# A change to a kernel

A Trainium2 kernel in raw Bass. Each change is traced through the code before it is run; then its result is given, and at the end why.

## The inputs

The reference program's inputs, by name, type and shape:

~~~text
x: float32 [4, 256, 256]
ctx_2048: float32 [4, 1601, 256]
mask_BxSx4224_bf0: bool [4, 256, 528]
L0_attn_w_qkv: float32 [768, 256]
L0_attn_w_out: float32 [256, 256]
L0_xattn_wq: float32 [256, 256]
L0_xattn_wk: float32 [256, 256]
L0_xattn_wv: float32 [256, 256]
L0_xattn_wo: float32 [256, 256]
L0_ffn_w_gate: float32 [1024, 256]
L0_ffn_w_up: float32 [1024, 256]
L0_ffn_w_down: float32 [256, 1024]
L1_attn_Wq: float32 [256, 2048]
L1_attn_Wkvc: float32 [256, 64]
L1_attn_Wkdec: float32 [64, 512]
L1_attn_Wvdec: float32 [64, 512]
L1_attn_Wqrope: float32 [256, 1024]
L1_attn_Wkrope: float32 [64, 256]
L1_attn_Wo: float32 [3072, 256]
L1_xattn_Wq: float32 [256, 256]
L1_xattn_Wg: float32 [256, 256]
L1_xattn_bg: float32 [256]
L1_xattn_Wkv: float32 [512, 256]
L1_xattn_Wo: float32 [256, 256]
L1_ffn_w_gate: float32 [256, 8]
L1_ffn_w1: float32 [8, 256, 512]
L1_ffn_w3: float32 [8, 256, 512]
L1_ffn_w2: float32 [8, 512, 256]
~~~

## The kernel

This version passes the check below. Parts that the changes do not touch are left out, as marked.

~~~python
import numpy as np
import concourse.bass as bass
from concourse import mybir
from contextlib import ExitStack
F32 = mybir.dt.float32
F32R = mybir.dt.float32r
BF16 = mybir.dt.bfloat16
U32 = mybir.dt.uint32
I32 = mybir.dt.int32
ACT = mybir.ActivationFunctionType
ALU = mybir.AluOpType
AX = mybir.AxisListType.X
P = 128
B, S, E = 4, 256, 256
KT = E // P
TPB = S // P
NT = B * TPB
# ... lines 18 to 36 left out
H1, KV1, HD, RD, LAT = 16, 4, 128, 64, 64
RH = RD // 2
SC1 = float(HD + RD) ** -0.5
PAIRS = H1 // 2
Z_EPS = 1e-6
DX = 16
HT = P // DX
NE, TOPK, FI = 8, 2, 512
CAP = 30.0
FM = FI // P
TOKENS = B * S
# ... lines 48 to 55 stand in the diff
def constants():
    c = np.zeros((P, C_N), np.float32)
    c[:, C_ID:C_ID + P] = np.eye(P)
    q, k = np.arange(P)[:, None], np.arange(P)[None, :]
    d0 = q - k
    d1 = (q % WIN) + WIN - k
    c[:, C_WMASK:C_WMASK + P] = np.where((d0 >= 0) & (d0 <= WIN), 0, NEG)
    c[:, C_WMASK + P:C_WMASK + 2 * P] = np.where((d1 >= 0) & (d1 <= WIN), 0, NEG)
    c[:, C_BLK:C_BLK + P] = (q // D0) == (k // D0)
    c[:, C_HM:C_HM + 8] = (np.arange(P)[:, None] // D0) == np.arange(8)[None, :]
    c[:, C_TRI:C_TRI + NE * NE] = (np.arange(NE)[None, :] < np.arange(NE)[:, None]).reshape(1, -1)
# ... lines 67 to 72 stand in the diff
    c[:, C_SIN:C_SIN + H1 * RH] = np.sin(ang).reshape(1, -1)
    return c
def causal_bias():
    d = np.where(np.arange(P)[:, None] >= np.arange(P)[None, :], 0, NEG)
    return np.concatenate([d, np.zeros((P, P)), d], 1).astype(np.float32)
def build(nc, d, xs, ys, out):
    with ExitStack() as ctx:
        def sb(name, shape, dt=F32):
            return ctx.enter_context(nc.sbuf_tensor(name, shape, dt))
# ... lines 82 to 92 left out
            def cut(self, *shape, dt=F32):
                n = int(np.prod(shape))
                words = -(-n // 2) if dt == BF16 else n
                assert self.at + words <= self.words, (self.at, words, self.words)
                v = arena[:, self.base + self.at:self.base + self.at + words]
                self.at += words
                if dt != F32:
                    v = v.bitcast(dt)
                names = " ".join("abcd"[:len(shape)])
                if len(shape) == 1:
                    return v
                return v.rearrange(f"p ({names}) -> p {names}", **dict(zip("abcd", shape)))
        PS = [ctx.enter_context(nc.psum_tensor(f"bank{i}", [P, 512], F32)) for i in range(8)]
        cst = sb("cst", [P, C_N])
        ident = cst[:, C_ID:C_ID + P]
        blk = cst[:, C_BLK:C_BLK + P]
        hmask = cst[:, C_HM:C_HM + 8]
        tri = cst[:, C_TRI:C_TRI + NE * NE].rearrange("p (a b) -> p a b", a=NE)
        ident16 = sb("ident16", [P, P], BF16)
        cbias = sb("cbias", [P, 3 * P], BF16)
# ... lines 113 to 119 stand in the diff
        mv = sb("mv", [P, 4, 2])
        rstd = sb("rstd", [P, 4])
        w_qkv = sb("w_qkv", [P, KT, 3 * E])
        w_x0 = sb("w_x0", [P, 4, KT, E])
        w_x1_split, = same_place(w_x1_split=5 * KT * E)
# ... lines 125 to 143 left out
        U2, U1, U3 = Region(0, N2), Region(N2, N1), Region(N2 + N1, N3)
        ctxT, ctxR = [None, None], [None, None]
        for n in (LO, HI):
            U1.start(n * SLOT)
            ctxT[n] = U1.cut(KT, CTX)
            ctxR[n] = U1.cut(CB, E + 2)
        U1.start(SLOT)
        vpad = U1.cut(2, 3, H0 * D0P)
# ... lines 152 to 158 stand in the diff
        w_qT = U1.cut(H1, E)
        w_qr_at = U1.at
        w_qr = U1.cut(KT, H1, RD)
        w_rot = U1.cut(H1, RH)
        U1.start(KT * H1 * P + PAIRS * E)
        w_qh = U1.cut(KT, H1, P)
        U1.start(w_qr_at)
        dx = [U1.cut(2, KT, S), U1.cut(2, KT, S)]
        w_f32 = U2.cut(3, 2 * FF)
        U2.start(0)
        w_oh = U2.cut(H1, E)
# ... lines 170 to 209 left out
        late = Region(NE * EXP_W, N2 + N1 + N3 - NE * EXP_W)
        eq = late.cut(2, 512)
        qf = late.cut(2, KT, S)
        eat = late.cut(2, KT, S)
        eav = late.cut(2, TPB, E)
        late.start(9984 - (NE * EXP_W - N2 - N1))
# ... lines 216 to 222 stand in the diff
        hT = late.cut(FM, P)
        yt = late.cut(2, E)
        late.start(router_at)
        rt = late.cut(NT, NE)
        rt2 = late.cut(NT, NE)
        wgt = late.cut(NT, NE)
        slots = late.cut(NT, NE)
        rtop = late.cut(NT)
        rsm = late.cut(NT)
        rsi = late.cut(NT)
        shi = late.cut(NT)
        ssm = late.cut(NT)
        w_lo, w_hi = late.cut(NT), late.cut(NT)
        rcmp = late.cut(TPB, NE, NE)
        rcm2 = late.cut(TPB, NE, NE)
        kept16 = late.cut(NT, NE, dt=BF16)
# ... lines 239 to 245 stand in the diff
        eskip = late.cut(NE)
        tcmp = late.cut(TILES, NE)
        tab = late.cut(2, TILES)
        table = late.cut(2, TILES, dt=I32)
        y_lo = arena[:, 0:NT * E].rearrange("p (t e) -> p t e", t=NT)
        y_hi = arena[:, NT * E:2 * NT * E].rearrange("p (t e) -> p t e", t=NT)
# ... lines 252 to 262 left out
        names = """ld_const ld_x ld_xrow ld_attn0 ld_x0 ld_x1 ld_ctxT ld_ctxR ld_ffn ld_lat ld_cbias ld_wq ld_wo ld_out
            const_set ln_var ln_rstd ln_done xT_raw xT_done
            a_q a_k0 a_k1v0 a_v12 a_q_sb a_k0_sb a_k1_sb a_v_sb a_s a_max a_exp a_rinv a_norm
            a_pt a_pt_even a_pt_odd a_o a_o_sb a_y ld_rest ld_wo0
            b_q b_k b_v hi_part lo_part c_Thi c_Tlo c_Rhi c_Rlo wk_split b_s b_max b_exp b_t b_pt_hi b_pt b_o b_o_sb b_ot b_ot_sb b_y
            x_k x_exp x_kf x_kf_hi x_kf_lo x_m1 x_m1_sb x_m1T x_m1T_sb x_kv x_kvbd
            w_abs w_sum w_scale w_round w_tern
            f_sc f_fac f_round f_q f_qT f_qT_sb f_gu f_sig f_h f_hsc f_hround f_hq f_hqT f_hqT_sb f_y
# ... lines 271 to 277 stand in the diff
        G = {n: sem(n) for n in names}
        y_got = ("y_got01", "y_got23", "y_got45", "y_got67")
        def r32(a):
            if a.dtype == F32R:
# ... lines 282 to 285 left out
            else:
                at -= N2
                t, rows = U1_split, N1
                if at % (N2 + N1 + N3) >= N1:
# ... lines 290 to 295 stand in the diff
        def _(sp):
            def load(dst, src, s):
                sp.dma_start(dst, src).then_inc(G[s], 16)
            load(xT[:, :, 0:S], d["xT"][:, :, 0:S], "ld_x")
            load(w_qkv[:, :, :], d["w_qkv"], "ld_attn0")
            load(cst[:, :], d["cst"], "ld_const")
            load(xT[:, :, S:B * S], d["xT"][:, :, S:B * S], "ld_rest")
            load(w_o0, d["w_o0"], "ld_wo0")
            load(x_row[:, :, :], d["x"].rearrange("(t p) e -> p t e", p=P), "ld_xrow")
            for n in range(4):
                load(w_x0[:, n, :, :], d[f"w_x0_{n}"], "ld_x0")
            def load_ctxT(b):
                load(ctxT[LO], d["ctxT"][b], "ld_ctxT")
            def load_ctxR(b):
                src = d["ctx"][b]
                load(ctxR[LO][:, 0:CB - 1, 0:E], src[0:(CB - 1) * P, :].rearrange("(t p) e -> p t e", p=P), "ld_ctxR")
                load(ctxR[LO][0:CLAST, CB - 1, 0:E], src[(CB - 1) * P:CTX, :], "ld_ctxR")
            load_ctxT(0)
            load_ctxR(0)
            for n in range(5):
                load(w_x1[:, n, :, :], d[f"w_x1_{n}"], "ld_x1")
            load(bg[:, :], d["bg"], "ld_x1")
            for n in range(3):
                load(w_f32[:, n, :], d[f"w_f{n}"], "ld_ffn")
            sp.wait_ge(G["const_set"], 6)
# ... lines 321 to 327 stand in the diff
            load(w_kd[:, :, :], d["w_kd"], "ld_lat")
            load(w_vd[:, :, :], d["w_vd"], "ld_lat")
            load(w_rt[:, :, :], d["w_rt"], "ld_lat")
            for b in range(1, B):
                sp.wait_ge(G["b_s"], 4 * TPB * b)
                sp.wait_ge(G["x_k"], CP * b)
                load_ctxT(b)
                sp.wait_ge(G["b_o"], TPB * b)
                sp.wait_ge(G["x_m1"], CP * b)
                load_ctxR(b)
            sp.wait_ge(G["w_tern"], 3)
            load(w_oh, d["w_oh"], "ld_wo")
            sp.wait_ge(G["b_o"], 2 * B)
            load(w_qT, d["w_qT"], "ld_wq")
            load(w_qr, d["w_qr"], "ld_wq")
            for n in range(NE):
                if n == 0:
                    sp.wait_ge(G["d_w"], NT)
                if (n + 1) * EXP_W > N2 >= n * EXP_W:
                    sp.wait_ge(G["d_y"], NT)
                    sp.wait_ge(G["d_o"], B * PAIRS)
                load(w_all[:, n, :], d["w_exp"][:, n, :], "ld_exp")
# ... lines 350 to 379 stand in the diff
            sp.wait_ge(G["ld_out"], 16 * NT)
        @block.gpsimd
        def _(pool):
            g = nc.gpsimd
            g.memset(vpad, 0.0).then_inc(G["const_set"], 1)
            g.memset(ones[:, :], 1.0).then_inc(G["const_set"], 1)
            g.memset(magic[:, :], MAGIC).then_inc(G["const_set"], 1)
            g.memset(mhalf[:, :], -0.5).then_inc(G["const_set"], 1)
            pool.wait_ge(G["const_set"], 2)
            g.tensor_scalar(r32(ctxR[LO][:, :, E:E + 2]), ones[:, 0:2 * CB].rearrange("p (t c) -> p t c", t=CB), 0.0, None, ALU.mult).then_inc(G["const_set"], 1)
            g.memset(zeros, 0.0).then_inc(G["const_set"], 1)
            pool.wait_ge(G["ld_const"], 16)
            g.tensor_copy(ident16[:, :], ident).then_inc(G["const_set"], 1)
            g.tensor_copy(wmask16, cst[:, C_WMASK:C_WMASK + 2 * P].rearrange("p (t k) -> p t k", t=2)).then_inc(G["const_set"], 1)
            pool.dma_start(cbias[:, :], d["cbias"]).then_inc(G["ld_cbias"], 16)
            steps = [0]
            def rstd_of(n):
                s = n % 4
                pool.wait_ge(G["ln_var"], n + 1)
                g.tensor_scalar(rstd[:, s:s + 1], mv[:, s, 1:2], LN_EPS, None, ALU.add).then_inc(G["pool_step"], 1)
# ... lines 400 to 402 left out
            for n in range(FILLS * B + 8):
                b, i = divmod(n, FILLS)
                if n < FILLS * B:
                    pool.wait_ge(G["a_rinv"], n + 1)
                    g.tensor_tensor(sm[:, n % 4, :, :], sm[:, n % 4, :, :],
                                    rinv[:, n % 8, :].unsqueeze(2).broadcast_to([P, 4, P]), ALU.mult).then_inc(G["a_norm"], 1)
                if i == 5 and b > 0:
                    for t in range(TPB):
                        rstd_of(2 * (b - 1) + t)
# ... lines 412 to 417 stand in the diff
                for n in range(CP * b, CP * (b + 1)):
                    words = 2 * E if n % CP < CP - 1 else E
                    pool.wait_ge(G["x_kf_hi"], n + 1)
                    low, high = r32(kf_lo[:, n % 3, 0:words]), r32(kf_hi[:, n % 2, 0:words])
                    g.tensor_tensor(low, kf_lo[:, n % 3, 0:words], high.bitcast(F32), ALU.subtract).then_inc(G["x_kf_lo"], 1)
                rstd_of(NT + 2 * b)
            rstd_of(2 * NT - 1)
            def rotate(dst, src, parts, heads, half):
                cos = cst[0:parts, C_COS:C_COS + heads * RH].rearrange("p (h r) -> p h r", h=heads)
                sin = cst[0:parts, C_SIN:C_SIN + heads * RH].rearrange("p (h r) -> p h r", h=heads)
                x1, x2 = src[:, :, 0:RH], src[:, :, RH:RD]
                o1, o2 = dst[:, :, 0:RH], dst[:, :, RH:RD]
                t = w_rot[0:parts, 0:heads, :]
                o, a1, b1, op = ((o1, x1, x2, ALU.subtract), (o2, x2, x1, ALU.add))[half]
# ... lines 432 to 445 left out
            def norm_p(p):
                for h in (2 * p, 2 * p + 1):
                    pool.wait_ge(G["d_rinv"], h + 1)
                    for j, (a, z) in enumerate(((0, 1), (1, 3))):
                        g.tensor_scalar(dp[:, h % 6, a:z, :], dp[:, h % 6, a:z, :], dri[:, h % 8, j:j + 1], 1.0,
                                        ALU.mult, ALU.mult).then_inc(G["d_norm"], 1)
# ... lines 452 to 459 left out
                rstd_of(3 * NT + 2 * (B - 1) + t)
            for b in range(B + 2):
                if b < B:
                    for t in range(TPB):
# ... lines 464 to 480 stand in the diff
        def _(act):
            a = nc.scalar
            act.wait_ge(G["const_set"], 8)
            def xT_copy(stage, b):
                n = stage * B + b
                act.wait_ge(G["xT_raw"], n + 1)
                a.activation(xT[:, :, b * S:(b + 1) * S], PS_xT[stage][:, :].rearrange("p (k t) -> p k t", k=KT),
                             ACT.Copy).then_inc(G["xT_done"], 1)
            def a_query(b):
                act.wait_ge(G["a_q"], b + 1)
                a.activation(qT[:, b % 2, :, :], PS[5][:, :].rearrange("p (k t) -> p k t", k=KT), ACT.Copy,
                             scale=float(D0) ** -0.5).then_inc(G["a_q_sb"], 1)
# ... lines 493 to 684 left out
            act.wait_ge(G["xT_done"], B + 1)
# ... lines 686 to 692 left out
            act.wait_ge(G["xT_done"], 2 * B)
            d_split_w(1)
            d_keys(0, 1)
            NP = B * PAIRS
            for p in range(NP + 4):
# ... lines 698 to 715 left out
                if 3 <= p < NP + 3:
                    act.wait_ge(G["d_o"], p - 2)
                    a.activation(doT[:, (p - 3) % DO_RING, :], PS[6][:, 0:S], ACT.Copy).then_inc(G["d_o_sb"], 1)
# ... lines 719 to 732 left out
            def r_tanh(b):
                act.wait_ge(G["r_log"], b + 1)
                a.activation(rt[:, 2 * b:2 * b + 2, :], PS[7][:, 0:TPB * NE].rearrange("p (t e) -> p t e", t=TPB), ACT.Tanh,
                             scale=1.0 / CAP).then_inc(G["r_act"], 1)
            def r_exp(b):
                act.wait_ge(G["r_v"], b + 1)
                a.activation(rt[:, 2 * b:2 * b + 2, :], rt2[:, 2 * b:2 * b + 2, :], ACT.Exp, scale=CAP).then_inc(G["r_exp"], 1)
            for b in range(B - 1):
                e_gate(b)
# ... lines 742 to 755 stand in the diff
                    act.wait_ge(G[f"m_st{slot}"], used)
                a.activation(yt[:, slot, :], PS[4][:, 0:E], ACT.Copy).then_inc(G["m_y_sb"], 1)
            def m_tokens(i, slot):
                act.wait_ge(G["m_xT"], i + 1)
                a.activation(xgT[:, slot, :, :], PS[5][:, 0:KT * P].rearrange("p (k t) -> p k t", k=KT),
                             ACT.Copy).then_inc(G["m_xT_sb"], 1)
            def m_step(i, h, slot, first=False, last=False, used=True):
                act.wait_ge(G["m_g"], i + 1)
                if not first:
                    act.wait_ge(G["m_h"], i)
                a.activation(sa, PS[0][:, :], ACT.Silu).then_inc(G["m_silu"], 1)
                if not last:
                    m_tokens(i + 1, 1 - slot)
                if not first:
                    m_rows(i - 1, 1 - slot, (h if slot else h - 1) * 16 if used else None)
# ... lines 771 to 781 left out
        def _(dve):
            v = nc.vector
            steps = [0]
            def link(ins):
                ins.then_inc(G["dve_step"], 1)
                steps[0] += 1
                dve.wait_ge(G["dve_step"], steps[0])
# ... lines 789 to 793 left out
            def ln_end(n):
                s, t = n % 4, n % NT
                dve.wait_ge(G["ln_rstd"], n + 1)
                v.tensor_scalar(x_row[:, t, :], res[:, s, :], mv[:, s, 0:1], rstd[:, s:s + 1], ALU.subtract,
                                ALU.mult).then_inc(G["ln_done"], 1)
            def add_rows(bank, at, t):
                return lambda o: v.tensor_tensor(o, PS[bank][:, at:at + E], x_row[:, t, :], ALU.add)
            dve.wait_ge(G["const_set"], 8)
            def a_keys0(b, g):
                dve.wait_ge(G["a_k0"], b + 1)
                v.tensor_tensor(kmask[:, b % 2, 0, 4 * g:4 * g + 4, :], PS[6][:, 0:S].unsqueeze(1).broadcast_to([P, 4, S]),
                                hmask[:, 4 * g:4 * g + 4].unsqueeze(2).broadcast_to([P, 4, S]), ALU.mult).then_inc(G["a_k0_sb"], 1)
# ... lines 806 to 830 left out
            def lo(out, src, high, s):
                v.tensor_tensor(r32(out), src, r32(high).bitcast(F32), ALU.subtract).then_inc(G[s], 1)
# ... lines 833 to 863 left out
            def b_out(u):
                dve.wait_ge(G["b_o"], u + 1)
                v.tensor_scalar(xo, PS[7][:, 0:E], bsum[:, 5:6], None, ALU.mult).then_inc(G["b_o_sb"], 1)
# ... lines 867 to 872 left out
            def f_quant(t):
                dve.wait_ge(G["f_round"], t + 1)
                v.tensor_scalar(fq[:, t, :], fr, MAGIC, QMAX, ALU.subtract, ALU.min).then_inc(G["f_q"], 1)
            def f_factors(a, z):
                dve.wait_ge(G["f_sc"], z)
                v.tensor_tensor(fs[:, a:z, 3:5], fs[:, a:z, 1:2].broadcast_to([P, z - a, 2]),
                                wsc[:, 0:2].unsqueeze(1).broadcast_to([P, z - a, 2]), ALU.mult).then_inc(G["f_fac"], 1)
# ... lines 880 to 886 left out
            def b_split_qk(b):
                dve.wait_ge(G["hi_part"], 3 * b + 1)
                v.scalar_tensor_tensor(out=r32(xq[LO]), in0=PS[0][:, :].rearrange("p (k t) -> p k t", k=KT), scalar=float(E) ** -0.5,
                                       in1=r32(xq[HI]).bitcast(F32), op0=ALU.mult, op1=ALU.subtract).then_inc(G["lo_part"], 1)
# ... lines 891 to 901 left out
            for b in range(B):
# ... lines 903 to 908 left out
                for c in range(CP):
# ... lines 910 to 914 left out
                    v.scalar_tensor_tensor(out=k1, in0=PS[KBANKS[c % 4]][:, 0:words], scalar=0.0,
                                           in1=k1, op0=ALU.max, op1=ALU.add).then_inc(G["x_kf"], 1)
# ... lines 917 to 934 left out
                for k in range(KT):
                    v.tensor_scalar(kvd[:, b, k, P:P + HT], hmask, m1[:, k, E:E + 1], None, ALU.mult).then_inc(G["dve_step"], 1)
                    steps[0] += 1
                v.tensor_tensor(kvd[:, b, :, 0:P], PS[6][:, 0:KT * P].rearrange("p (k e) -> p k e", k=KT),
                                blk.unsqueeze(1).broadcast_to([P, KT, P]), ALU.mult).then_inc(G["x_kvbd"], 1)
# ... lines 940 to 958 left out
            def f_hidden(t):
                j, i = t % 2, t
                for c in range(2):
                    dve.wait_ge(G["f_sig"], 2 * t + c + 1)
                    dve.wait_ge(G["f_gu"], 4 * t + 2 * c + 2)
                    v.tensor_tensor(hh[:, j, c * 512:(c + 1) * 512], sg[:, c, :], PS[2 + 2 * c][:, :], ALU.mult).then_inc(G["f_h"], 1)
# ... lines 965 to 969 left out
                v.tensor_tensor(fh[:, j, 3:4], fh[:, j, 2:3], fs[:, i, 4:5], ALU.mult).then_inc(G["f_hsc"], 1)
                v.tensor_tensor(fh[:, j, 4:5], fh[:, j, 1:2], wsc[:, 2:3], ALU.mult).then_inc(G["dve_step"], 1)
                steps[0] += 1
            def f_hidden_quant(t):
                j = t % 2
                dve.wait_ge(G["f_hround"], t + 1)
                v.tensor_scalar(hq[:, j, :], hr, MAGIC, QMAX, ALU.subtract, ALU.min).then_inc(G["f_hq"], 1)
# ... lines 977 to 1018 left out
            NP = B * PAIRS
# ... lines 1020 to 1044 left out
                        ln_end(3 * NT + 2 * (b - 1) + t)
            d_ln(NT - 2)
            d_ln(NT - 1)
            for t in range(TPB):
                ln_end(3 * NT + 2 * (B - 1) + t)
# ... lines 1050 to 1058 stand in the diff
                link(v.tensor_reduce(rtop[:, at], rt[:, at, :], AX, ALU.max))
                v.tensor_tensor(rt2[:, at, :], rt[:, at, :], each(rtop, at), ALU.subtract).then_inc(G["r_v"], 1)
            def each(x, at):
                return x[:, at].unsqueeze(2).broadcast_to([P, TPB, NE])
            def r_choose(b):
                at = slice(2 * b, 2 * b + 2)
                dve.wait_ge(G["r_exp"], b + 1)
                link(v.tensor_reduce(rsm[:, at], rt[:, at, :], AX, ALU.add))
                link(v.reciprocal(rsi[:, at], rsm[:, at]))
                link(v.tensor_tensor(wgt[:, at, :], rt[:, at, :], each(rsi, at), ALU.mult))
                other = wgt[:, at, :].unsqueeze(2).broadcast_to([P, TPB, NE, NE])
                own = wgt[:, at, :].unsqueeze(3).broadcast_to([P, TPB, NE, NE])
                link(v.tensor_tensor(rcm2, other, own, ALU.is_equal))
                link(v.tensor_tensor(rcm2, rcm2, tri.unsqueeze(1).broadcast_to([P, TPB, NE, NE]), ALU.mult))
                link(v.tensor_tensor(rcmp, other, own, ALU.is_gt))
                link(v.tensor_tensor(rcmp, rcmp, rcm2, ALU.add))
                link(v.tensor_reduce(rt2[:, at, :], rcmp, AX, ALU.add))
                link(v.tensor_scalar(rt2[:, at, :], rt2[:, at, :], float(TOPK), None, ALU.is_lt))
                v.tensor_copy(kept16[:, at, :], rt2[:, at, :]).then_inc(G["r_kept"], 1)
                link(v.tensor_tensor(wgt[:, at, :], wgt[:, at, :], rt2[:, at, :], ALU.mult))
            def r_place(b):
                at = slice(2 * b, 2 * b + 2)
                dve.wait_ge(G["r_count"], b + 1)
                first = cst[:, C_EROW:C_EROW + NE].unsqueeze(1).broadcast_to([P, TPB, NE])
                link(v.tensor_tensor(slots[:, at, :], PS[7][:, TPB * NE:2 * TPB * NE].rearrange("p (t e) -> p t e", t=TPB),
                                     first, ALU.add))
                link(v.tensor_tensor(slots[:, at, :], slots[:, at, :], rt2[:, at, :], ALU.mult))
                pair_rows(tok_rows, at, "r_rows")
# ... lines 1087 to 1094 left out
            v.tensor_scalar(before16, cbias[:, 0:P], 0.0, None, ALU.is_lt).then_inc(G["r_set"], 1)
            v.tensor_copy(ones16, ones[:, :]).then_inc(G["r_set"], 1)
            def e_ln(b):
                dve.wait_ge(G["e_y"], b + 1)
                for t in range(TPB):
                    ln_begin(4 * NT + 2 * b + t, add_rows(3, t * E, 2 * b + t))
            def e_features(b):
# ... lines 1102 to 1104 left out
                v.scalar_tensor_tensor(out=qf[:, s, :, :].rearrange("p k t -> p (k t)"), in0=PS[4 + s][:, :], scalar=0.0,
                                       in1=eq[:, s, :], op0=ALU.max, op1=ALU.add).then_inc(G["e_qf"], 1)
            def e_divide(b):
                dve.wait_ge(G["e_nd"], 2 * b + 2)
                parts = lambda t: PS[t][:, 0:KT * (P + HT)].rearrange("p (f c) -> p f c", f=KT)
                for t in range(TPB):
                    ins = v.tensor_scalar(eri[:, t, :].rearrange("p (f h) -> p f h", f=KT), parts(t)[:, :, P:P + HT],
                                          Z_EPS, None, ALU.add)
# ... lines 1113 to 1117 left out
                for t in range(TPB):
                    v.tensor_tensor(eav[:, b % 2, t, :].rearrange("p (f h d) -> p f h d", f=KT, h=HT),
                                    parts(t)[:, :, 0:P].rearrange("p f (h d) -> p f h d", h=HT),
                                    eri[:, t, :].rearrange("p (f h) -> p f h", f=KT).unsqueeze(3).broadcast_to([P, KT, HT, DX]),
                                    ALU.mult).then_inc(G["e_av"], 1)
            def e_gated(b):
                dve.wait_ge(G["e_avT"], b + 1)
# ... lines 1125 to 1135 stand in the diff
                    e_gated(b)
# ... lines 1137 to 1148 stand in the diff
            link(v.tensor_tensor(ecmp, count.unsqueeze(2).broadcast_to([P, NE, NE]),
                                 thr.unsqueeze(1).broadcast_to([P, NE, NE]), ALU.is_gt))
            link(v.tensor_reduce(etiles, ecmp, AX, ALU.add))
            link(v.tensor_tensor(ecm2, tri, etiles.unsqueeze(1).broadcast_to([P, NE, NE]), ALU.mult))
            link(v.tensor_reduce(eends, ecm2, AX, ALU.add))
            link(v.tensor_tensor(eends, eends, etiles, ALU.add))
            link(v.tensor_scalar(eskip, etiles, -float(P), float(TOKENS), ALU.mult, ALU.add))
            link(v.tensor_tensor(tcmp, tile_no.unsqueeze(2).broadcast_to([P, TILES, NE]),
                                 eends.unsqueeze(1).broadcast_to([P, TILES, NE]), ALU.is_ge))
            link(v.tensor_reduce(tab[:, 0, :], tcmp, AX, ALU.add))
            link(v.tensor_tensor(tcmp, tcmp, eskip.unsqueeze(1).broadcast_to([P, TILES, NE]), ALU.mult))
            link(v.tensor_reduce(tab[:, 1, :], tcmp, AX, ALU.add))
            link(v.scalar_tensor_tensor(out=tab[:, 1, :], in0=tile_no, scalar=float(P), in1=tab[:, 1, :], op0=ALU.mult, op1=ALU.add))
# ... lines 1162 to 1173 stand in the diff
                v.tensor_tensor(hs, sa, PS[1][:, :], ALU.mult).then_inc(G["m_h"], 1)
            def m_hiddenT(i):
                dve.wait_ge(G["m_hT"], i + 1)
                v.tensor_copy(hT, PS[2][:, :].rearrange("p (m t) -> p m t", m=FM)).then_inc(G["m_hT_sb"], 1)
            m_hidden(0)
            with dve.Fori(0, TILES - 1) as i:
                m_hiddenT(i)
                m_hidden(i + 1)
# ... lines 1182 to 1188 stand in the diff
                                                  op0=ALU.mult, op1=ALU.add)
                return add
            for t in range(NT + 1):
                if t < NT:
                    ln_begin(5 * NT + t, add_experts(t))
# ... lines 1194 to 1196 left out
        def _(pe):
# ... lines 1198 to 1203 left out
            def to_xT(stage, b):
                pe.wait_ge(G["ln_done"], (0, 2, 3, 4)[stage] * NT + 2 * b + 2)
                for k in range(KT):
                    for t in range(TPB):
                        ins = mm(PS_xT[stage][:, k * S + t * P:k * S + (t + 1) * P], x_row[:, 2 * b + t, k * P:(k + 1) * P],
                                 ident, is_transpose=True)
                ins.then_inc(G["xT_raw"], 1)
            pe.wait_ge(G["const_set"], 8)
# ... lines 1212 to 1274 left out
            def a_project_out(b):
# ... lines 1276 to 1279 left out
                else:
                    pe.wait_ge(G["xT_done"], b)
                last = H0 * D0P // P - 1
# ... lines 1283 to 1324 left out
            def b_project_qk(b):
                seq = lambda k: xT[:, k, b * S:(b + 1) * S]
                pe.wait_ge(G["xT_done"], b + 1)
# ... lines 1328 to 1403 left out
            def x_keys(b):
                wk = lambda k: [w_x1[:, 0, k, :], wk_hi[:, k, :]]
                def key_fill(c):
                    if c < 2:
                        if b > 0:
                            pe.wait_ge(G["b_pt"], 8 * b)
                        else:
                            pe.wait_ge(*((G["xT_done"], B) if c else (G["a_pt_odd"], FILLS * B // 2)))
# ... lines 1412 to 1457 left out
            def f_transpose(b):
# ... lines 1459 to 1461 left out
                else:
                    pe.wait_ge(*((G["f_qT_sb"], b) if b < 3 else (G["xT_done"], B + b - 2)))
# ... lines 1464 to 1482 left out
            pe.wait_ge(G["const_set"], 9)
# ... lines 1484 to 1547 left out
            def d_latent(b):
                seq = lambda k: xT[:, k, b * S:(b + 1) * S]
                pe.wait_ge(G["xT_done"], B + b + 1)
# ... lines 1551 to 1581 left out
            def d_query(p):
                b, q = divmod(p, PAIRS)
                pe.wait_ge(G["xT_done"], B + b + 1)
                if p == 0:
                    pe.wait_ge(G["f_sig"], 2 * NT)
                elif p == 1:
                    pe.wait_ge(G["xT_done"], 2 * B)
# ... lines 1589 to 1600 left out
            pe.wait_ge(G["xT_done"], 2 * B - 1)
# ... lines 1602 to 1627 left out
            def d_values(p):
# ... lines 1629 to 1632 left out
                else:
                    pe.wait_ge(G["d_o_sb"], p)
# ... lines 1635 to 1639 left out
            def d_out(t):
                b = t // TPB
                pe.wait_ge(G["d_o_sb"], PAIRS * (b + 1))
                if t % TPB == 0 and b > 0:
                    pe.wait_ge(G["xT_done"], 2 * B + b)
# ... lines 1645 to 1651 left out
            NP = B * PAIRS
# ... lines 1653 to 1676 left out
            def e_feature_rows(bank, b, n, s):
                pe.wait_ge(G["xT_done"], 2 * B + b + 1)
# ... lines 1679 to 1682 left out
            def e_gate(b):
                if b == 0:
                    pe.wait_ge(G["d_q_sb"], NP)
                elif b == 2:
                    pe.wait_ge(G["d_exp"], 4 * NP)
                e_feature_rows(b, b, 3, "e_g")
            def e_query(b):
                pe.wait_ge(*((G["e_qf"], b - 1) if b >= 2 else (G["d_t_sb"], 2 * NP)))
# ... lines 1691 to 1705 left out
            def e_out(b):
                pe.wait_ge(G["e_at"], b + 1)
                pe.wait_ge(*((G["ln_var"], 4 * NT + 2 * b) if b else (G["e_sig"], 8)))
                for t in range(TPB):
                    ins = project(PS[3][:, t * E:(t + 1) * E], lambda k: eat[:, b % 2, k, t * P:(t + 1) * P], lambda k: w_x1[:, 4, k, :])
                ins.then_inc(G["e_y"], 1)
            def r_logits(b):
                pe.wait_ge(G["xT_done"], 3 * B + b + 1)
                if b > 1:
                    pe.wait_ge(G["r_rows"], 2 * (b - 1))
                for t in range(TPB):
                    ins = project(PS[7][:, t * NE:(t + 1) * NE], lambda k: xT[:, k, b * S + t * P:b * S + (t + 1) * P],
                                  lambda k: w_rt[:, k, :])
                ins.then_inc(G["r_log"], 1)
            def r_count(b):
                pe.wait_ge(G["r_kept"], b + 1)
                if b + 1 < B:
                    pe.wait_ge(G["r_act"], b + 2)
                if b > 0:
                    pe.wait_ge(G["r_rows"], 2 * b)
                else:
                    pe.wait_ge(G["r_set"], 2)
                for t in range(2 * b, 2 * b + 2):
                    at = TPB * NE + t % 2 * NE
                    o = PS[7][:, at:at + NE]
                    for u in range(t):
                        mm(o, ones16, kept16[:, u, :], start=u == 0, stop=False)
                    ins = mm(o, before16, kept16[:, t, :], start=t == 0)
                if b == B - 1:
                    at = 2 * TPB * NE
                    for t in range(NT):
                        ins = mm(PS[7][:, at:at + NE], ones16, kept16[:, t, :], start=t == 0, stop=t == NT - 1)
                ins.then_inc(G["r_count"], 1)
            for b in range(B - 1):
                e_gate(b)
            pe.wait_ge(G["ln_var"], 4 * NT)
# ... lines 1742 to 1760 stand in the diff
                pe.wait_ge(G[f"m_x{slot}"], count)
                for k in range(KT):
                    ins = mm(PS[5][:, k * P:(k + 1) * P], xg[:, slot, k * P:(k + 1) * P], ident, is_transpose=True)
                ins.then_inc(G["m_xT"], 1)
            def m_half(n, e, slot, s):
                ins = project(PS[n][:, :], lambda k: xgT[:, slot, k, :],
                              lambda k: w_all[:, bass.ds(e, 1), (n * KT + k) * FI:(n * KT + k + 1) * FI])
# ... lines 1768 to 1773 left out
            def m_down(i, e, free=True):
                pe.wait_ge(G["m_hT_sb"], i + 1)
                if free:
                    pe.wait_ge(G["m_y_sb"], i)
# ... lines 1778 to 1781 left out
            def m_step(i, h, slot, first=False, last=False, free=True):
                e = expert(i)
                pe.wait_ge(G["m_xT_sb"], i + 1)
                m_half(0, e, slot, "m_g")
                if not first:
                    m_hiddenT(i - 1)
                if not last:
                    m_tokens(1 - slot, (h + (2 if slot else 1)) * 16)
                m_half(1, e, slot, "m_u")
                if not first:
                    m_down(i - 1, expert(i - 1), free)
            pe.wait_ge(G["ld_exp"], 16 * NE)
            pe.wait_ge(G["r_table"], 1)
# ... lines 1795 to 1807 left out
def kernel(**inputs):
# ... lines 1809 to 1828 left out
    a["eye4"] = np.ascontiguousarray(np.broadcast_to(np.eye(LAT, dtype=np.float32)[:, None], (LAT, KV1, LAT)))
    halves = lambda w, h: w.reshape(-1, h, RH, 2).transpose(0, 1, 3, 2).reshape(-1, h, RD)
    a["w_kr"] = np.ascontiguousarray(halves(i["L1_attn_Wkrope"], KV1))
    a["w_kd"] = np.ascontiguousarray(i["L1_attn_Wkdec"].reshape(LAT, KV1, HD).transpose(2, 1, 0))
    a["w_vd"] = np.ascontiguousarray(i["L1_attn_Wvdec"].reshape(LAT, KV1, HD).transpose(2, 1, 0))
    a["w_rt"] = pack(i["L1_ffn_w_gate"])
    a["w_qT"] = np.ascontiguousarray(i["L1_attn_Wq"].reshape(E, H1, HD).transpose(2, 1, 0))
    a["w_qr"] = np.ascontiguousarray(halves(i["L1_attn_Wqrope"], H1).reshape(KT, P, H1, RD).transpose(1, 0, 2, 3))
    a["w_oh"] = np.ascontiguousarray(i["L1_attn_Wo"].reshape(H1, HD + RD, E)[:, :HD].transpose(1, 0, 2))
    per = lambda w: w.reshape(NE, -1, P, w.shape[2]).transpose(2, 0, 1, 3).reshape(P, NE, -1)
    a["w_exp"] = np.concatenate([per(i[f"L1_ffn_w{n}"]) for n in (1, 3, 2)], axis=2)
# ... lines 1840 to 1847 stand in the diff
~~~

## The check

Each version is built for the chip and then run in the instruction-level simulator with its race detector on. The run must end, and the outputs must be finite and agree with the reference within bounds. A version can fail by a data race, a semaphore race, a deadlock, NaN or inf, wrong values, a read of memory that it has not written, or a refusal by the build. The simulator fills memory that was never written with NaN and refuses most reads of bytes that still belong to an earlier tile.

## Change 1, to the kernel above

~~~diff
--- before.py
+++ after.py
@@ -48,8 +48,8 @@
 TILES = TOKENS * TOPK // P + NE - 1
 ROWS = NE * TOKENS + (TILES - TOKENS * TOPK // P) * P
 EXP_W = 2 * KT * FI + FM * E
-C_ID, C_WMASK, C_BLK, C_HM, C_TRI, C_COS, C_SIN, C_THR, C_EROW, C_TILE, C_N = (
-    int(n) for n in np.cumsum([0, P, 2 * P, P, 8, NE * NE, H1 * RH, H1 * RH, NE, NE, TILES]))
+C_ID, C_WMASK, C_BLK, C_HM, C_TRI, C_COS, C_SIN, C_THR, C_EROW, C_TILE, C_TOK, C_N = (
+    int(n) for n in np.cumsum([0, P, 2 * P, P, 8, NE * NE, H1 * RH, H1 * RH, NE, NE, TILES, TOPK * NT]))
 NEG = -1e30
 LO, HI = 0, 1
 KBANKS = (4, 5, 0, 1)
@@ -67,6 +67,8 @@
     c[:, C_THR:C_THR + NE] = P * np.arange(NE)
     c[:, C_EROW:C_EROW + NE] = TOKENS * np.arange(NE) + 1
     c[:, C_TILE:C_TILE + TILES] = np.arange(TILES)
+    c[:, C_TOK:C_TOK + NT] = 1 + P * np.arange(NT)[None, :] + np.arange(P)[:, None]
+    c[:, C_TOK + NT:C_TOK + 2 * NT] = TOKENS
     freqs = (1.0 / np.float32(10000.0) ** (np.arange(0, RD, 2, dtype=np.float32) / np.float32(RD))).astype(np.float32)
     ang = np.outer(np.arange(H1, dtype=np.float32), freqs).astype(np.float32)
     c[:, C_COS:C_COS + H1 * RH] = np.cos(ang).reshape(1, -1)
@@ -113,7 +115,8 @@
         ones = sb("ones", [P, P])
         magic = sb("magic", [P, 1])
         mhalf = sb("mhalf", [P, 1])
-        x_row = sb("x_row", [P, NT, E])
+        x_ids = sb("x_ids", [P, NT, E + 2])
+        x_row = x_ids[:, :, 0:E]
         xT = sb("xT", [P, KT, B * S])
         res = sb("res", [P, 4, E])
         stats = sb("stats", [P, 4, 6])
@@ -152,7 +155,7 @@
         w_o0 = U1.cut(H0 * D0P // P, E)
         oT = U1.cut(H0 * D0P // P, S)
         wmask16 = U1.cut(2, P, dt=BF16)
-        zeros = U1.cut(E)
+        zeros = U1.cut(E + 2)
         U1.start(0)
         w_qe = U1.cut(KT, H1, P)
         w_vo = U1.cut(PAIRS, E)
@@ -216,7 +219,7 @@
         gate = late.cut(B, KT, S)
         router_at = late.at
         late.start(0)
-        xg = late.cut(2, E)
+        xg = late.cut(2, E + 2)
         xgT = late.cut(2, KT, P)
         sa = late.cut(FI)
         hs = late.cut(FI)
@@ -239,7 +242,7 @@
         before16 = late.cut(P, dt=BF16)
         ones16 = late.cut(P, dt=BF16)
         tok_rows = late.cut(2, NT, dt=U32)
-        out_rows = late.cut(2, NT, dt=U32)
+        y_ids = late.cut(2, dt=U32)
         chosen = late.cut(NT, NE)
         etiles = late.cut(NE)
         eends = late.cut(NE)
@@ -271,7 +274,7 @@
             d_w d_w_sb d_c d_c_sb d_k d_k_sb d_rot d_q d_q_sb d_s d_max d_exp d_rinv d_norm
             d_t d_t_sb d_o d_o_sb d_y
             e_g e_sig e_q e_exp e_qf e_nd e_av e_avT e_at e_y
-            ld_zero ld_exp r_set r_log r_act r_exp r_v r_kept r_count r_rows r_out_rows r_scat r_table
+            ld_zero ld_exp r_set r_log r_act r_exp r_v r_kept r_count r_rows m_ids r_scat r_table
             m_x0 m_x1 m_xT m_xT_sb m_g m_u m_silu m_h m_hT m_hT_sb m_y m_y_sb m_st0 m_st1
             y_got01 y_got23 y_got45 y_got67
             dve_step pool_step""".split()
@@ -290,6 +293,7 @@
                     t, rows, at = U3_split, N3, at - N1
             assert at < rows
             return bass.AP(t, at, [[rows, a.ap[0][1]]] + list(a.ap[1:]))
+        xs_words = xs.rearrange("r w -> (r w)").unsqueeze(1)
         block = ctx.enter_context(nc.Block())
         PS_xT = [PS[5], PS[0], PS[7], PS[6]]
         @block.sync
@@ -321,7 +325,7 @@
             xs_tiles = xs.rearrange("(t p) e -> p t e", p=P)
             for at in range(0, ROWS // P, NT):
                 n = min(NT, ROWS // P - at)
-                load(xs_tiles[:, at:at + n, :], zeros.unsqueeze(1).broadcast_to([P, n, E]), "ld_zero")
+                load(xs_tiles[:, at:at + n, :], zeros.unsqueeze(1).broadcast_to([P, n, E + 2]), "ld_zero")
             load(w_kvc[:, :, :], d["w_kvc"], "ld_lat")
             load(w_ki[:, :, 0:LAT], d["eye4"], "ld_lat")
             load(w_kr[:, :, :], d["w_kr"], "ld_lat")
@@ -350,30 +354,26 @@
             def load_rows(i, slot):
                 row = sp.value_load(table[0:1, 1, bass.ds(i, 1)], min_val=0, max_val=ROWS - P)
                 sp.dma_start(xg[:, slot, :], xs[bass.ds(row, P), :]).then_inc(G[f"m_x{slot}"], 16)
-            def store_rows(i, slot):
-                sp.wait_ge(G["m_y_sb"], i + 1)
-                sp.dma_start(ys[bass.ds(i * P, P), :], yt[:, slot, :]).then_inc(G[f"m_st{slot}"], 16)
-            def m_step(i, slot, first=False, last=False):
-                if not last:
-                    sp.wait_ge(G["m_xT"], i + 1)
-                    load_rows(i + 2, slot)
-                if not first:
-                    store_rows(i - 1, 1 - slot)
+            def m_step(i, slot):
+                sp.wait_ge(G["m_xT"], i + 1)
+                sp.wait_ge(G["m_ids"], i + 1)
+                load_rows(i + 2, slot)
             sp.wait_ge(G["r_table"], 2)
             sp.wait_ge(G["r_scat"], 16 * TOPK * NT)
             load_rows(0, 0)
             load_rows(1, 1)
-            m_step(0, 0, first=True)
+            m_step(0, 0)
             m_step(1, 1)
             m_step(2, 0)
             with sp.Fori(1, TILES // 2 - 1) as h:
                 m_step(h * 2 + 1, 1)
                 m_step(h * 2 + 2, 0)
-            m_step(TILES - 2, 1, last=True)
-            m_step(TILES - 1, 0, last=True)
-            store_rows(TILES - 1, 0)
             sp.wait_ge(G["m_st0"], 16 * (TILES // 2 + 1))
             sp.wait_ge(G["m_st1"], 16 * (TILES // 2))
+            for t in range(0, NT, 2):
+                for c, o in enumerate((y_lo, y_hi)):
+                    at = 1 + c * TOKENS + t * P
+                    load(o[:, t:t + 2, :], ys[at:at + 2 * P, :].rearrange("(t p) e -> p t e", p=P), y_got[t // 2])
             for t in range(NT):
                 sp.wait_ge(G["ln_done"], 5 * NT + t + 1)
                 sp.dma_start(out[t * P:(t + 1) * P, :], x_row[:, t, :]).then_inc(G["ld_out"], 16)
@@ -412,6 +412,8 @@
             pool.wait_ge(G["a_y"], B)
             pool.wait_ge(G["ld_zero"], 16 * (NE + 1))
             g.tensor_scalar(r32(ctxR[HI][:, :, E:E + 2]), ones[:, 0:2 * CB].rearrange("p (t c) -> p t c", t=CB), 1.0, None, ALU.mult).then_inc(G["const_set"], 1)
+            for c in range(TOPK):
+                g.tensor_copy(x_ids[:, :, E + c], cst[:, C_TOK + c * NT:C_TOK + (c + 1) * NT]).then_inc(G["const_set"], 1)
             for b in range(B):
                 if b > 0:
                     rstd_of(NT + 2 * b - 1)
@@ -464,17 +466,37 @@
                         rstd_of(4 * NT + 2 * b + t)
                 if b >= 2:
                     pool.wait_ge(G["r_rows"], 2 * b - 2)
+                if b == 2:
+                    pool.wait_ge(G["const_set"], 11)
                 for t in range(2 * b - 4, 2 * b - 2) if b >= 2 else ():
                     for c in range(TOPK):
-                        g.indirect_dma_start(xs, bass.IndirectOffsetOnAxis(ap=tok_rows[:, c, t:t + 1], axis=0),
-                                             x_row[:, t, :], None).then_inc(G["r_scat"], 16)
-            pool.wait_ge(G["r_out_rows"], 2)
-            pool.wait_ge(G["m_st0"], 16 * (TILES // 2 + 1))
-            pool.wait_ge(G["m_st1"], 16 * (TILES // 2))
-            for t in range(NT):
-                for c, o in enumerate((y_lo, y_hi)):
-                    g.indirect_dma_start(o[:, t, :], None, ys,
-                                         bass.IndirectOffsetOnAxis(ap=out_rows[:, c, t:t + 1], axis=0)).then_inc(G[y_got[t // 2]], 16)
+                        z = E + 1 + c
+                        g.indirect_dma_start(xs_words, bass.IndirectOffsetOnAxis(ap=tok_rows[:, c, t:t + 1], axis=0),
+                                             x_ids[:, t, 0:z], None).then_inc(G["r_scat"], 16)
+            def m_ids(slot, loaded, stored=None):
+                pool.wait_ge(G[f"m_x{slot}"], loaded)
+                if stored is not None:
+                    pool.wait_ge(G[f"m_st{slot}"], stored)
+                g.tensor_scalar(y_ids[:, slot:slot + 1], xg[:, slot, E:E + 1], xg[:, slot, E + 1:E + 2], None, ALU.add).then_inc(G["m_ids"], 1)
+            def m_store(i, slot):
+                pool.wait_ge(G["m_ids"], i + 1)
+                pool.wait_ge(G["m_y_sb"], i + 1)
+                g.indirect_dma_start(ys, bass.IndirectOffsetOnAxis(ap=y_ids[:, slot:slot + 1], axis=0),
+                                     yt[:, slot, :], None).then_inc(G[f"m_st{slot}"], 16)
+            def m_steps(h):
+                m_ids(0, (h + 2) * 16, (h + 1) * 16)
+                m_store(h * 2 + 1, 1)
+                m_ids(1, (h + 2) * 16, (h + 1) * 16)
+                m_store(h * 2 + 2, 0)
+            m_ids(0, 16)
+            m_ids(1, 16)
+            m_store(0, 0)
+            m_steps(0)
+            with pool.Fori(1, TILES // 2 - 1) as h:
+                m_steps(h)
+            m_ids(0, (TILES // 2 + 1) * 16, TILES // 2 * 16)
+            m_store(TILES - 2, 1)
+            m_store(TILES - 1, 0)
             for n in range(5 * NT, 6 * NT):
                 rstd_of(n)
         @block.scalar
@@ -742,14 +764,14 @@
             xT_copy(2, B - 1)
             e_gate(B - 1)
             e_exp(0)
-            for b in range(B + 2):
-                if b >= 2:
-                    r_exp(b - 2)
+            for b in range(B + 3):
                 if b + 1 < B:
                     e_exp(b + 1)
-                if 1 <= b <= B:
-                    xT_copy(3, b - 1)
-                    r_tanh(b - 1)
+                if b >= 3:
+                    r_exp(b - 3)
+                if 2 <= b <= B + 1:
+                    xT_copy(3, b - 2)
+                    r_tanh(b - 2)
             def m_rows(i, slot, used=None):
                 act.wait_ge(G["m_y"], i + 1)
                 if used is not None:
@@ -1050,9 +1072,10 @@
             def pair_rows(o, at, s):
                 link(v.tensor_reduce(shi[:, at], slots[:, at, :], AX, ALU.max))
                 link(v.tensor_reduce(ssm[:, at], slots[:, at, :], AX, ALU.add))
-                v.tensor_scalar(o[:, 1, at], shi[:, at], -1.0, None, ALU.add).then_inc(G[s], 1)
-                v.scalar_tensor_tensor(out=o[:, 0, at], in0=ssm[:, at], scalar=-1.0, in1=shi[:, at],
-                                       op0=ALU.add, op1=ALU.subtract).then_inc(G[s], 1)
+                link(v.scalar_tensor_tensor(out=ssm[:, at], in0=ssm[:, at], scalar=-1.0, in1=shi[:, at],
+                                            op0=ALU.add, op1=ALU.subtract))
+                v.tensor_scalar(o[:, 1, at], shi[:, at], -1.0, float(E + 2), ALU.add, ALU.mult).then_inc(G[s], 1)
+                v.tensor_scalar(o[:, 0, at], ssm[:, at], float(E + 2), None, ALU.mult).then_inc(G[s], 1)
             def r_top(b):
                 at = slice(2 * b, 2 * b + 2)
                 dve.wait_ge(G["r_act"], b + 1)
@@ -1125,11 +1148,13 @@
                 v.tensor_tensor(eat[:, b % 2, :, :], PS[2][:, :].rearrange("p (k t) -> p k t", k=KT), gate[:, b, :, :],
                                 ALU.mult).then_inc(G["e_at"], 1)
             e_features(0)
-            for b in range(B + 2):
+            for b in range(B + 3):
                 if b < B:
                     e_divide(b)
-                if b >= 2:
-                    r_top(b - 2)
+                if 1 <= b <= B:
+                    e_ln(b - 1)
+                if b >= 3:
+                    r_top(b - 3)
                 if b + 1 < B:
                     e_features(b + 1)
                 if b < B:
@@ -1137,12 +1162,9 @@
                 if 1 <= b <= B:
                     for t in range(TPB):
                         ln_end(4 * NT + 2 * (b - 1) + t)
-                if b >= 2:
-                    r_choose(b - 2)
-                if b < B:
-                    e_ln(b)
-                if b >= 2:
-                    r_place(b - 2)
+                if b >= 3:
+                    r_choose(b - 3)
+                    r_place(b - 3)
             count = PS[7][:, 2 * TPB * NE:(2 * TPB + 1) * NE]
             thr, tile_no = cst[:, C_THR:C_THR + NE], cst[:, C_TILE:C_TILE + TILES]
             ecmp, ecm2 = rcmp[:, 0, :, :], rcm2[:, 0, :, :]
@@ -1162,12 +1184,6 @@
             v.tensor_scalar(table[:, 0, :], tab[:, 0, :], float(NE - 1), None, ALU.min).then_inc(G["r_table"], 1)
             v.tensor_copy(table[:, 1, :], tab[:, 1, :]).then_inc(G["r_table"], 1)
             r_weights()
-            link(v.tensor_tensor(eends, eends, etiles, ALU.subtract))
-            link(v.tensor_scalar(eends, eends, float(P), 1.0, ALU.mult, ALU.add))
-            link(v.tensor_tensor(eends, eends, cst[:, C_EROW:C_EROW + NE], ALU.subtract))
-            link(v.tensor_tensor(slots, slots, eends.unsqueeze(1).broadcast_to([P, NT, NE]), ALU.add))
-            link(v.tensor_tensor(slots, slots, rt2, ALU.mult))
-            pair_rows(out_rows, slice(0, NT), "r_out_rows")
             def m_hidden(i):
                 dve.wait_ge(G["m_silu"], i + 1)
                 dve.wait_ge(G["m_u"], i + 1)
@@ -1182,7 +1198,7 @@
             m_hiddenT(TILES - 1)
             def add_experts(t):
                 def add(o):
-                    dve.wait_ge(G[y_got[t // 2]], 2 * 16 * TOPK)
+                    dve.wait_ge(G[y_got[t // 2]], 16 * TOPK)
                     link(v.scalar_tensor_tensor(out=o, in0=y_lo[:, t, :], scalar=w_lo[:, t:t + 1], in1=x_row[:, t, :],
                                                 op0=ALU.mult, op1=ALU.add))
                     return v.scalar_tensor_tensor(out=o, in0=y_hi[:, t, :], scalar=w_hi[:, t:t + 1], in1=o,
@@ -1742,19 +1758,21 @@
             to_xT(2, B - 1)
             e_query(0)
             e_gate(B - 1)
-            for b in range(B + 2):
+            for b in range(B + 3):
                 if b + 1 < B:
                     e_query(b + 1)
                 if b < B:
                     e_attend(b)
+                if 1 <= b <= B:
+                    e_out(b - 1)
+                if b < B:
                     e_transpose(b)
-                    e_out(b)
-                if 1 <= b <= B:
-                    pe.wait_ge(*((G["xT_done"], 3 * B + b - 1) if b > 1 else (G["d_o_sb"], NP)))
-                    to_xT(3, b - 1)
-                    r_logits(b - 1)
-                if b >= 2:
-                    r_count(b - 2)
+                if 2 <= b <= B + 1:
+                    pe.wait_ge(*((G["xT_done"], 3 * B + b - 2) if b > 2 else (G["d_o_sb"], NP)))
+                    to_xT(3, b - 2)
+                    r_logits(b - 2)
+                if b >= 3:
+                    r_count(b - 3)
             def expert(i):
                 return pe.value_load(table[0:1, 0, bass.ds(i, 1)], min_val=0, max_val=NE - 1)
             def m_tokens(slot, count):
@@ -1840,8 +1858,8 @@
     nc = bacc.Bacc("TRN2", target_bir_lowering=False, num_devices=1)
     dr = {k: nc.dram_tensor(f"in_{k}", v.shape, F32, kind="ExternalInput").ap() for k, v in a.items()}
     out = nc.dram_tensor("out", (B * S, E), F32, kind="ExternalOutput").ap()
-    xs = nc.dram_tensor("xs", (ROWS, E), F32, kind="Internal").ap()
-    ys = nc.dram_tensor("ys", (TILES * P, E), F32, kind="Internal").ap()
+    xs = nc.dram_tensor("xs", (ROWS, E + 2), F32, kind="Internal").ap()
+    ys = nc.dram_tensor("ys", (1 + TOPK * TOKENS, E), F32, kind="Internal").ap()
     build(nc, dr, xs, ys, out)
     r = run(nc, [{f"in_{k}": v for k, v in a.items()}], core_ids=[0])
     return r.results[0]["out"].reshape(B, S, E)
~~~

### Trace

1. The hunks, in order.
 - Constants: `C_TOK` adds TOPK*NT = 16 columns to `cst`. They hold 1+token and then TOKENS.
 - `x_ids` is [P, NT, E+2], and `x_row` is its view over 0:E. `zeros` and `xg` grow by two words a row. `out_rows` becomes `y_ids`. Semaphore `m_ids` replaces `r_out_rows`. `xs_words` is added.
 - SP: the zero fill is E+2 wide, the stores leave, `load_rows` also waits on `m_ids`, and SP now loads `y_lo`/`y_hi` plainly.
 - Pool: two id copies, a scatter by word offset, a loop of `m_ids`/`m_store`, and the final gathers gone.
 - ACT, DVE and PE: the e/r pipeline is one trip deeper, and `e_ln`/`e_out` move to b-1.
 - DVE: `pair_rows` scales by E+2, and the out_rows chain is removed. `add_experts` waits for 32.
 - DRAM: `xs` is (ROWS, 258), `ys` is (2049, 256).

2. Numbers. TILES = 16+7 = 23 and ROWS = 8192+896 = 9088 = 71*128. The zero loop over range(0, 71, 8) gives 9 DMAs = 144, and Pool waits for `16 * (NE + 1)` = 144. The old m_* bounds rest on TILES//2 = 11.

3. Are the ids right? The first choice copies 257 words, so word E = 1+token and word E+1 stays zero from the fill. The second copies 258 words and adds TOKENS. `y_ids` = E word + E+1 word gives 1+token or 1+token+1024. A padding row gives 0, the spare row. SP reads from `1 + c * TOKENS + t * P`; the last read ends at 1+1024+768+256 = 2049, inside `ys`. Each token has exactly two choices because `tri` breaks ties, so every row from 1 to 2048 is written.

4. Offsets. `ssm` becomes (sum-1)-shi, linked before its use, then times 258. The other is (shi-1)*258. The largest is under 9088*258 = 2,344,704, below 2^24, so the fp32 arithmetic the Trainium skill describes for VectorE is exact. `r_weights` is left out; if it read `ssm` it would now see a changed value, but the printed lines do not show that it does. `shi` and `slots` keep their meaning, and the later removed change to `slots` came after `r_weights()`.

5. Is the scatter legal? `xs_words` has rows of one word while the source has 257 or 258. The index must step by one word and the source must fix the run length. The printed lines do not show the builder's rule. The highest scattered row lies within expert 7's 1024 rows, so no run leaves `xs`. Destinations are disjoint, and `r_scat` reaches 16*16 = 256, as SP waits.

6. Id columns. `const_set` was 9 after the ctxR[HI] write, and the two copies make 11. Pool waits for 11 before its first scatter. All increments are Pool's, PE's wait for 9 is still the ctxR[HI] one, and `ld_const` was waited for earlier. DVE writes only columns 0:E of `x_ids`, so bytes do not meet.

7. Pool loop. The order is ids0, ids1, store0, then for h=0: ids2, store1, ids3, store2. With h=1, `m_ids(0, 48, 32)` is tile 4: three loads on slot 0 (0,2,4) and two stores (0,2). With h=9 it is tile 20: 176 loaded = 11 loads, 160 stored = 10 stores; ids21 likewise. After the loop `m_ids(0, 192, 176)` is tile 22: 12 loads and 11 stores (0..20). Then store21 and store22. Finals are m_st0 = 12*16 and m_st1 = 11*16, equal to SP's waits.

8. Could it deadlock? SP's load i+2 needs ids i, which needs store i-2, which needs `m_y_sb` i-1. PE gives that row in step i-1, whose `m_tokens` needs only load i. Load i needs ids i-2. ACT's `m_rows(i-1)` needs store i-3, behind only ids i-2. No cycle. SP issues loads 2..22: steps 0,1,2, then 3..20.

9. Overwrites. `xg` is reloaded only after both `m_xT` and `m_ids`. `y_ids[slot]` is rewritten only after `m_st{slot}`, and `m_store` waits on `m_ids` before its offsets are read. `yt` is reused after ACT's `m_st` wait. Each `m_st` has one store in flight.

10. The shifted `late` cuts. xg 516, xgT 512, sa 512, hs 512, hT 512, yt 512 end at 3076, where 3072 was. The last four words now fall on `eav` slot 0 (eq, qf, eat fill 3072). `eav` is last read by PE's transposes, long before `m_y`; `xgT` touches the first words of `qf`, read by PE before `m_xT`. Both are ordered by PE's own sequence. The room behind `zeros` in U1 is in unseen lines.

11. Deeper pipeline, trip b=3.
 - PE: attend 3, out 2, transpose 3, to_xT(3,1), logits 1, count 0.
 - DVE: divide 3, ln 2, top 0, gated 3, ln_end 2, choose 0, place 0.
 - ACT: exp 0, xT_copy(3,1), tanh 1.

 `e_out(2)` needs e_at 3 (trip 2) and ln_var 4NT+4 from `e_ln(1)` (trip 2). `r_top(0)` needs r_act 1 from ACT trip 2. `r_count(0)` needs r_kept 1 and r_act 2, the latter from tanh 1, which needs logits 1, issued before. It closes.

12. First and last trips. At b=2 PE waits d_o_sb NP before PS[6]; at b=3 it waits xT_done 3B+1, the copy of block 0. At b=6 only count 3 and place 3 run. `r_logits(n)` still precedes `r_count(n-1)`, so PS[7] keeps its order. PS[3] is rewritten by `e_out(b)` after ln_var 4NT+2b, hence after `e_ln(b-1)` read it. `eat` slot b%2 is rewritten after `e_avT` b+1, which PE gives after `e_out(b-2)`.

13. Pool against DVE. At Pool b=2 the rstd pair of block 2 comes before the wait r_rows 2. DVE trip 3 needs that pair in `ln_end` and then gives r_rows 2 in `r_place(0)`. At b=5 r_rows 8 comes from place 3. No cycle.

14. Final loads. Each y_got receives two DMAs = 32, matching `16 * TOPK`. `y_lo`/`y_hi` overlay expert weights; store 22 follows PE's last `m_down`, so the last m_st waits cover those reads.

15. Row 0 of `ys`. Padding rows repeat index 0 inside one store, and stores 21 and 22 can both hit row 0 with no wait between them. The Trainium skill says repeated scatter indices leave one writer's data, and two DMAs are not ordered. Row 0 is never read, so values stand. A detector resolving scattered rows could report a write against a write. The earlier scatters into `xs` are also in flight together, but their rows are disjoint, so they do not settle this.

16. Weighing. Counts, ranges and orders agree. What remains is the unordered writes of the spare row, the one-word destination rows, and the unseen `r_weights` and U1 room. The riskiest new access is the Pool read and rewrite of `xg`/`y_ids`, closed by `sp.wait_ge(G["m_ids"], i + 1)` and the `m_st{slot}` wait in `m_ids`. The forecast is a pass, with a data race on `ys` row 0 as the nearest alternative.

Verdict before the run: it passes the check (chance of passing: 69 in 100).

### Result

The version failed with a data race.

~~~text
RaceCondition: Single-core race (core 0)
WRITE(ys) without proper synchronization with prior op WRITE(ys) that updates m_st1 to 176, but this WRITE only waited on m_st1 >= 160. Both are SDMA packets (numbered per (queue, engine) ring, over the whole run, in the order their producers registered them): prior is packets on SWDGE queue 0 (qPoolDynamic) engines 0,1,2,3,4,5,6,7,8,9,10,11,12,13,14,15 (#38 on engine 0); current is packets on SWDGE queue 0 (qPoolDynamic) engines 0,1,2,3,4,5,6,7,8,9,10,11,12,13,14,15 (#39 on engine 0): the two DMAs spray these bytes over their engines differently (or the simulator does not know which engine mo [cut]
Prior Instruction I-939 :  PL DMACopy out=[dt.float32@ys_set:[[256, 2049], [1, 256]]] in=[dt.float32@arena_set+27396:[[32568, 128], [1, 256]], dt.uint32@arena_set+32033:[[32568, 128], [1, 1]], R[Pool_last_index_937]] queue=qPoolDynamic mode=Copy oob_is_err=True cce_op=AluOpType.bypass single_packet=False ant_dge_precooked=False  update:S[m_st1]+=16
Current Instruction I-944 :  PL DMACopy out=[dt.float32@ys_set:[[256, 2049], [1, 256]]] in=[dt.float32@arena_set+27140:[[32568, 128], [1, 256]], dt.uint32@arena_set+32032:[[32568, 128], [1, 1]], R[Pool_last_index_942]] queue=qPoolDynamic mode=Copy oob_is_err=True cce_op=AluOpType.bypass single_packet=False ant_dge_precooked=False  update:S[m_st0]+=16
~~~

## Trying a fix

Step 15 found it. I-939 is store 21, raising `m_st1` to 176; I-944 is store 22, which has seen only 160, and both may write `ys` row 0. The repair must wait for 176 between them, as the `m_ids` waits inside `m_steps` already do.

~~~diff
--- before.py
+++ after.py
@@ -497,4 +497,5 @@
             m_ids(0, (TILES // 2 + 1) * 16, TILES // 2 * 16)
             m_store(TILES - 2, 1)
+            pool.wait_ge(G["m_st1"], 16 * (TILES // 2))
             m_store(TILES - 1, 0)
             for n in range(5 * NT, 6 * NT):
~~~

Store 21 is the eleventh on slot 1, so 16 * 11 = 176 means its rows have landed before store 22 issues. Earlier neighbours are already ordered: each `m_ids` in `m_steps` waits for the store just before. Store 21 waits on nothing that follows it on Pool, so no cycle arises. The remaining risk is a fault after the stores, in the plain `ys` loads or in values, which the stopped run never reached. Chance of passing: 86 in 100.

The patched version passed the check.

The run confirms that the added wait ends the race and that no deadlock or wrong value was hidden behind it; the patched version was not run on a chip. The patch cures the fault for the check and gives up the overlap of the last two stores. "The repair must wait" is too strong: a second spare row of `ys`, one row for each slot, would likely serve too (not run).

## Why change 1 failed

The DMA page of the Trainium skill gives an author one order between the writes of two DMAs, the wait on the first one's completion semaphore; sharing a queue gives none. Before the change no such wait was needed, because `ys[bass.ds(i * P, P), :]` gave every tile rows of its own. The index-0 rows took that away. Token rows stay distinct, and `ys` is read from row 1 after both final `m_st` waits, so no load meets the row in dispute.

On a chip. Only the checker objects to this; by the code and the pages no harm to the result on a chip follows (not run).

The trace in hindsight. Step 15 named the pair and the rule; the error is in the weighing. "Row 0 is never read, so values stand" answers wrong values, but the check also fails unordered overlapping writes that nobody reads. Step 16 still ranked a known missing wait below a pass.

Step 15 also did not ask why only this pair was exposed. Carrying on step 7's counts would have shown it: each earlier store follows a wait for its predecessor, and only the last does not. Step 3 knew that padding gives index 0, but did not note that a wholly unused tile sends all its rows there, which makes a collision in the last two tiles likely.

Step 12 has a slip without effect on the outcome: at b=6 `r_exp(3)`, `r_top(3)` and `r_choose(3)` run too, not only count 3 and place 3.

To carry over. When two DMA stores may write the same row, a dummy row included, check for each such pair, the peeled last one included, that a wait on the earlier store's completion lies between them, or give them rows of their own. An unordered overlap of two stores' writes fails this check even if nobody reads the row.
